# A change to a kernel

A Trainium2 kernel in raw Bass. Each change is traced through the code before it is run; then its result is given, and at the end why.

## The inputs

From the reference program:

~~~python
kernel_name = 'mk_perceiver_d1_seqx_r4_7b1e54'
~~~

The reference program's inputs, by name, type and shape:

~~~text
x: float32 [32, 32, 256]
ctx_1024: float32 [32, 257, 256]
mask_1x1xSxS2_ik1: int32 [1, 1, 32, 257]
L0_xattn_Wq: float32 [256, 256]
L0_xattn_bq: float32 [256]
L0_xattn_Wk: float32 [256, 256]
L0_xattn_bk: float32 [256]
L0_xattn_Wv: float32 [256, 256]
L0_xattn_bv: float32 [256]
L0_xattn_Wo: float32 [256, 256]
L0_xattn_bo: float32 [256]
L0_attn_W_Q: float32 [256, 256]
L0_attn_W_K: float32 [256, 256]
L0_attn_W_V: float32 [256, 256]
L0_attn_W_O: float32 [256, 256]
L0_ffn_router_w: float32 [256, 8]
L0_ffn_w0_kernel: float32 [8, 256, 1368]
L0_ffn_w1_kernel: float32 [8, 256, 1368]
L0_ffn_wo_kernel: float32 [8, 1368, 256]
~~~

## The kernel

This version passes the check below. Parts that the changes do not touch are left out, as marked.

~~~python
from contextlib import ExitStack
import concourse.bass as bass
from concourse import mybir
F32 = mybir.dt.float32
F32R = mybir.dt.float32r
I32 = mybir.dt.int32
ALU = mybir.AluOpType
ACT = mybir.ActivationFunctionType
X = mybir.AxisListType.X
P = 128
B, S, D = 32, 32, 256
SC = 257
NH, DH = 16, 16
KH = D // P
BT = P // S
TT = B // BT
HG = P // S
G = NH // HG
E, CAP = 8, 32
# ... lines 20 to 22 left out
WF = 3
SP_ = SL // P
EPS = 1e-5
# ... lines 26 to 28 left out
MASKED = -1e20
HP = 2
NC_ = 128 + 128 + 16 + 8 + 8 + 128 + HP + 8 + 256
EARLY = 5
PICK, PLACE = 8, 5
def constants():
    import numpy as np
    p = np.arange(P)
    ident = np.eye(P)
    before = (p[:, None] < p[None, :])
# ... lines 39 to 44 left out
    slot = np.broadcast_to(np.arange(E * CAP) - E * CAP, (P, E * CAP))
    parts = [ident, before, np.repeat(cos, 2, 1), sin, -sin, np.tile(causal, (1, BT)), block, expert, slot]
    table = np.concatenate([np.asarray(t, np.float32) for t in parts], 1)
# ... lines 48 to 52 left out
def program(nc, stack, x, ctx_in, mask, weights, xbq, xbk, xbv, xbo, router, w0, w1, wo, table, out):
    def sb(name, shape, dt=F32, scope=stack):
        return scope.enter_context(nc.sbuf_tensor(name, shape, dt))
    def f(ap):
        return ap.bitcast(F32)
    tab = sb("tab", [P, NC_])
# ... lines 59 to 62 left out
    ident, before = column(P), column(P)
# ... lines 64 to 66 left out
    half = sb("half", [P, TT])
    zero = sb("zero", [P, E])
    WT_hi = sb("WT_hi", [P, 8, KH, D], F32R)
    WT_lo = sb("WT_lo", [P, 8, KH, D], F32R)
    x_sb = sb("x_sb", [P, TT, D])
    last_prob = sb("last_prob", [P, TT, NH, 2])
# ... lines 73 to 86 stand in the diff
    early = ExitStack()
    mask_i = sb("mask_i", [P, SC], I32, early)
    mask_add = sb("mask_add", [P, SC], scope=early)
    QT = sb("QT", [P, KH, TT * P], scope=early)
# ... lines 91 to 107 stand in the diff
    ctxT_lo = sb("ctxT_lo", [P, 2, KH, 2 * P], F32R, early)
    KT = sb("KT", [P, 2, KH, SC + 1], scope=early)
    Qb = sb("Qb", [P, 2, KH, HP, S], scope=early)
    Sc = sb("Sc", [P, 2, G, SC + 1], scope=early)
    Pr = sb("Pr", [P, 2, G, SC + 1], scope=early)
# ... lines 113 to 118 left out
    ln_bn = {w: sb("ln_bn" + w, [P, 6], scope=early) for w in "bc"}
    ln_mv = {w: sb("ln_mv" + w, [P, 2], scope=early) for w in "bc"}
# ... lines 121 to 127 stand in the diff
    qTb = sb("qTb", [P, KH, BT, HP, S], scope=early)
    sc2 = sb("sc2", [P, G, BT, S], scope=early)
    pr2 = sb("pr2", [P, G, BT, S], scope=early)
# ... lines 131 to 135 left out
    both_ = sb("both", [P, 2, EARLY, E], scope=early)
# ... lines 137 to 142 left out
    Vm = sb("Vm", [P, 2, NH // HP, 6 * DH], scope=early)
    PTd = sb("PTd", [P, G, HG, BT, S], scope=early)
# ... lines 145 to 153 left out
    Y = sb("Y", [P, TT, 2, D])
    fin = sb("fin", [P, 4, D])
# ... lines 156 to 162 stand in the diff
        p_ready p_inv p_normed v_zero pt_made pt0_ready pt1_ready o_made
        a_last a_lT_made a_lT a_sum a_oT_hi a_oT_lo a_wo_made a_x1
# ... lines 165 to 171 left out
    sm = {n: stack.enter_context(nc.semaphore(n)) for n in names}
    x_in = [stack.enter_context(nc.semaphore(f"x_in{i}")) for i in range(TT // 2)]
    w_in = [stack.enter_context(nc.semaphore(f"w_in{i}")) for i in range(8)]
    stats_moved = [stack.enter_context(nc.semaphore(f"stats_moved{i}")) for i in range(2)]
    ctx_in_sem = [stack.enter_context(nc.semaphore(f"ctx_in{i}")) for i in range(4)]
# ... lines 177 to 179 left out
        return min(P, HF - t * P)
    def product3(pe, dst, a_hi, a_lo, b_hi, b_lo, first, last):
# ... lines 182 to 195 stand in the diff
        for c, (t0, t1) in enumerate(CH):
            if t == t0:
                eng.wait_ge(raw_in[c], 16 * RAW_DMAS[c] * (e + 1))
    def exists(n, count):
        return not isinstance(n, int) or 0 <= n < count
# ... lines 201 to 206 left out
    def halves(ap):
        return ap.rearrange("p (k n) -> p k n", k=KH)
# ... lines 209 to 218 left out
    def inputs_of(t):
        return (bk[0], bk[1]) if t % 2 else (bk[5], bk[2])
    crossed_T = bk[7][:, D:2 * D]
    def spare(t):
        at_ = SC + 1 if not isinstance(t, int) or t < TT - 2 else 2 * P if t == TT - 2 else 3 * P
        return bank[:, 0:G, at_:at_ + P]
# ... lines 225 to 230 stand in the diff
        def run(eng):
            for j in range(3):
                step(j)
            with eng.Fori(3, TT - 1) as j:
# ... lines 235 to 237 left out
    def wait_freed(eng, name, half_, n, ring):
        eng.wait_ge(sm[name], max(NT * half_ + n - ring + 1, 0) + 1)
    ALL = E * HT
    def place(m):
        return divmod(m, NT)
# ... lines 243 to 264 stand in the diff
                dst = bias_raw[KH * i:KH * i + KH, :].rearrange("c (r x) -> c r x", r=HG)
# ... lines 266 to 278 stand in the diff
            sp.wait_ge(sm["p_normed"], b + 1)
            t = b // BT if isinstance(b, int) else (b - r) // BT
# ... lines 281 to 302 stand in the diff
            for c, (t0, t1) in enumerate(CH):
                if not first:
                    for s in ("split_act", "split_dve", "split_pool"):
                        sp.wait_ge(sm[s], HT * (e - 1) + t1 + 1)
                a, z = t0 * P, min(t1 * P, HF)
                for n, w in enumerate((w0, w1)):
                    src = w[bass.ds(e, 1), :, a:z] if not first else w[e:e + 1, :, a:z]
                    sp.dma_start(raw01[:, n, :, a:z], src.rearrange("a (k p) n -> p (a k) n", p=P)).then_inc(raw_in[c], 16)
                full = z // P * P
                src = wo[bass.ds(e, 1), a:full, :] if not first else wo[e:e + 1, a:full, :]
                sp.dma_start(raw2[:, t0:full // P, :], src.rearrange("a (t p) n -> p (a t) n", p=P)).then_inc(raw_in[c], 16)
                if full < z:
                    src = wo[bass.ds(e, 1), full:z, :] if not first else wo[e:e + 1, full:z, :]
                    sp.dma_start(raw2[0:z - full, HT - 1, :], src.rearrange("a p n -> p (a n)")).then_inc(raw_in[c], 16)
        sp.wait_ge(sm["o_made"], B)
        for moved in stats_moved:
            sp.wait_ge(moved, 16 * HG * B // 2)
# ... lines 320 to 323 left out
        for j in range(TT):
            sp.wait_ge(sm["fin_done"], j + 1)
            sp.dma_start(out_v[:, j, :], fin[:, j % 4, :]).then_inc(sm["out_done"], 16)
        sp.wait_ge(sm["out_done"], 16 * TT)
# ... lines 328 to 335 stand in the diff
                last = pe.transpose(dst[:, 0:3 * KH], bias_raw[:, :], ident[0:3 * KH, 0:3 * KH])
            elif kind == "w":
                pe.wait_ge(w_in[i], weight_in(i))
                for k in range(KH):
                    for o in range(KH):
# ... lines 341 to 359 stand in the diff
                    last = pe.transpose(dst[:, k * B:(k + 1) * B], last_raw[:, k * P:(k + 1) * P], ident[0:B, 0:B])
            elif kind == "kl":
                pe.wait_ge(sm["first_act"], n)
                pe.wait_ge(sm["first_dve"], sum(by_dve[:n]))
                for t in range(KH):
                    for k in range(KH):
                        last = product3(pe, dst[:, t * B:(t + 1) * B], WT_hi[:, 1, k, t * P:(t + 1) * P],
# ... lines 367 to 378 stand in the diff
            pe.wait_ge(ctx_in_sem[r], landed)
            if beyond(b, 4):
                pe.wait_ge(sm["pt1_ready"], b - 3)
            elif b > 0:
# ... lines 383 to 388 left out
            last.then_inc(sm["ctx_turned"], 1)
# ... lines 390 to 402 left out
        def values(b, r):
            if not exists(b, B):
                return
            pe.wait_ge(sm["k_ready"], b + 1)
            for t in range(2):
                for k in range(KH):
                    last = product3(pe, bk[5][:, t * D:(t + 1) * D], ctxT_hi[:, r % 2, k, t * P:(t + 1) * P],
                                    ctxT_lo[:, r % 2, k, t * P:(t + 1) * P], WT_hi[:, 2, k, :], WT_lo[:, 2, k, :],
                                    k == 0, k == KH - 1)
            last.then_inc(sm["v_made"], 1)
# ... lines 413 to 428 left out
        def turn_probs(b, r, t):
# ... lines 430 to 436 left out
            else:
                turned = min(b + 4, B) if isinstance(b, int) else b + 4
# ... lines 439 to 443 left out
            for g in range(G):
                dst = spare(0)[:, g, :] if t == 0 else bk[4][:, g * P:(g + 1) * P]
                last = pe.transpose(dst, Pr[:, r % 2, g, t * P:(t + 1) * P], ident)
            last.then_inc(sm["pt_made"], 1)
        def outputs(b, r, t):
# ... lines 449 to 455 left out
            if isinstance(b, int) and b == 0:
                pe.wait_ge(sm["w_lo"], 4)
# ... lines 458 to 471 left out
        def turn_weight(i):
            pe.wait_ge(w_in[i], weight_in(i))
            if i >= WF + 2:
                pe.wait_ge(sm["w_lo"], i - WF - 1)
            for k in range(KH):
                for o in range(KH):
                    last = pe.transpose(bk[(6, 7)[(i - WF) % 2]][:, k * D + o * P:k * D + (o + 1) * P],
                                        w_raw[:, i, o, k * P:(k + 1) * P], ident)
            last.then_inc(sm["w_made"], 1)
        def turn_last(t):
            if not exists(t, TT):
# ... lines 483 to 489 stand in the diff
                pe.wait_ge(sm["b_kT"], t)
                pe.wait_ge(sm["b_qT"], t)
            for k in range(KH):
                last = pe.transpose(last_at(t)[:, k * P:(k + 1) * P], Ot[:, k * P:(k + 1) * P], ident)
# ... lines 494 to 595 left out
        def turn_router(t):
# ... lines 597 to 599 left out
            for k in range(KH):
                last = pe.transpose(back(t)[:, k * P:(k + 1) * P], y2[:, k * P:(k + 1) * P], ident)
            last.then_inc(sm["c_yT_made"], 1)
        def logits(t):
            if not exists(t, TT):
                return
            pe.wait_ge(sm["c_yT"], t + 1)
# ... lines 607 to 620 stand in the diff
                elif u == 1:
                    scores(j - 2)
                elif u == 3:
# ... lines 624 to 629 stand in the diff
                outputs(b - 2, (u - 2) % 4, j - 3 if u < 3 else -1)
                if u > 0:
# ... lines 632 to 643 left out
                    turn_router(j - 3)
                elif u == 1:
# ... lines 646 to 654 stand in the diff
            n = (t1 - t0) * E
# ... lines 656 to 768 left out
        for t in range(TT):
            for k in range(2):
                last = pe.matmul(bk[t][:, 0:D], CT[:, t, k, :], Y[:, t, k, :], start=k == 0, stop=k == 1)
# ... lines 772 to 796 stand in the diff
            ac.activation(WT_hi[:, i, :, :], halves(bk[(6, 7)[(i - WF) % 2]]), ACT.Copy).then_inc(sm["w_hi"], 1)
        def split_ctx(b, r):
            if not exists(b, B):
                return
            ac.wait_ge(sm["ctx_turned"], b + 1)
            if beyond(b, 2):
                ac.wait_ge(sm["v_made"], b - 1)
            ac.activation(ctxT_hi[:, r % 2, :, :], halves(bk[4]), ACT.Copy).then_inc(sm["ctx_hi"], 1)
        def keep_keys(b, r):
# ... lines 806 to 810 left out
            for t in range(KH):
                last = ac.activation(KT[:, r % 2, t, 0:2 * P], bk[5][:, t * D:(t + 1) * D], ACT.Identity,
                                     bias=bk_col[:, t:t + 1])
            last.then_inc(sm["k_ready"], 1)
        def keep_values(b, r):
            if not exists(b, B):
                return
            ac.wait_ge(sm["v_made"], b + 1)
            if beyond(b, 4):
                ac.wait_ge(sm["o_made"], b - 3)
            else:
                ac.wait_ge(sm["v_zero"], 1)
            dst = V[:, r].rearrange("p t m x -> p (t m) x").rearrange("p m (a d) -> p m a d", d=DH)[:, :, 0::2, :]
            ac.activation(dst, bk[5].rearrange("p (m a d) -> p m a d", a=HP, d=DH), ACT.Copy).then_inc(sm["v_ready"], 1)
        def exps(b, r, gs):
            if not exists(b, B):
                return
            for g in gs:
                ac.wait_ge(sm["s_read"], 4 * b + g + 1)
                if g == 0 and beyond(b, 2):
                    ac.wait_ge(sm["pt_made"], 2 * b - 2)
                    ac.wait_ge(stats_moved[r % 2], 8 * HG * (b - r % 2))
# ... lines 833 to 868 left out
        def keep_self_values(t):
            if exists(t, TT):
                ac.wait_ge(sm["diag_zero"], 1)
# ... lines 872 to 898 left out
        def spread_probs(t):
            if not exists(t, TT):
                return
            ac.wait_ge(sm["diag_zero"], 1)
# ... lines 903 to 905 left out
            for b in range(2):
# ... lines 907 to 919 stand in the diff
                    split_norm(j - 1)
                exps(b, u, (0,))
                if u == 2:
# ... lines 923 to 928 stand in the diff
                    spread_probs(j - 2)
# ... lines 930 to 935 left out
                if u == 1:
                    self_exp(j - 2)
# ... lines 938 to 948 stand in the diff
                return
# ... lines 950 to 956 left out
        def keep_expert(half_, q):
            ac.wait_ge(sm["y_made"], done(half_, HT * q + HT - 1))
            for g in range(2):
                dst = Y[q * CAP:(q + 1) * CAP, g::4, one(half_), :].rearrange("p h a n -> p (h a) n")
# ... lines 961 to 1011 left out
        for m in range(ALL):
# ... lines 1013 to 1016 left out
            ac.activation(act[0:w, m % RH, :], bk[m % RH][0:w, 0:SL], ACT.Gelu_apprx_tanh).then_inc(sm["gelu_done"], 1)
# ... lines 1018 to 1020 left out
            ac.activation(hid_hi[0:w, m % RW, :], hid[0:w, m % RH, :], ACT.Copy).then_inc(sm["hhi_done"], 1)
# ... lines 1022 to 1024 left out
    @block_.vector
    def _(ve):
# ... lines 1027 to 1069 stand in the diff
              .then_inc(sm["w_lo"], 1)
        def split_ctx(b, r):
# ... lines 1072 to 1078 left out
        def maxima(b, r, pair, t):
# ... lines 1080 to 1084 left out
            for q in range(2):
# ... lines 1086 to 1089 left out
                ve.tensor_tensor_reduce(Sc[:, r % 2, g, 0:SC], bk[g][:, 0:SC], mask_add[:, :], -0.25, 3e38,
                                        ALU.add, ALU.min, nmax[:, r % 2, g:g + 1]).then_inc(sm["s_read"], 1)
        def invert_sums(b, r):
# ... lines 1093 to 1098 left out
            ve.reciprocal(rinv[:, r % 2, :], Pr[:, r % 2, :, SC]).then_inc(sm["p_inv"], 1)
        def keep_probs(b, r):
# ... lines 1101 to 1105 left out
            ve.tensor_copy(PT[:, r % 2, 1, :, :], bk[4].rearrange("p (g n) -> p g n", g=G)).then_inc(sm["pt1_ready"], 1)
# ... lines 1107 to 1121 left out
        def add_and_norm(t, who, part):
            if not exists(t, TT):
                return
            made, src, dst = ("a_wo_made", front(t), y1) if who == "b" else ("b_wo_made", back(t), y2)
# ... lines 1126 to 1156 left out
        def rotate(t):
# ... lines 1158 to 1163 left out
            turned = qk[:, :].rearrange("p (h d) -> p h d", d=DH)
# ... lines 1165 to 1237 left out
        def choose_early(c):
# ... lines 1239 to 1244 left out
            src = (share, rest)[c]
# ... lines 1246 to 1273 left out
        def choose(t):
            ve.wait_ge(sm["r_neg"], t - EARLY + 1)
            first, last = lowest[:, 0, one(t)], lowest[:, 1, one(t)]
# ... lines 1277 to 1287 left out
            ve.tensor_scalar(tile_of(chosen[:, 1], t), expert_no, last, None, ALU.is_equal).then_inc(sm["r_chosen"], 1)
# ... lines 1289 to 1291 left out
        def slots_of(t):
# ... lines 1293 to 1303 left out
            both = lambda a: a[:, :, one(t)].rearrange("p c a -> p (c a)")
# ... lines 1305 to 1308 left out
        def weigh(t):
            follow_ = (lambda n, ins: follow(t, n, ins)) if t >= EARLY else (lambda n, ins: step_on(ins))
            if t > 0:
                ve.wait_ge(sm["r_weighed"], t)
            ve.tensor_scalar(second[:, :], slot_no, slot_of[:, 1, one(t)], gate[:, 1, one(t)], ALU.is_equal, ALU.mult)
# ... lines 1314 to 1321 stand in the diff
                b = 4 * j + u
                invert_sums(b - 1, (u - 1) % 4)
# ... lines 1324 to 1331 left out
                elif u == 2:
                    split_cross(j - 1)
                    add_probs(j - 2)
                elif u == 3:
# ... lines 1336 to 1341 stand in the diff
                if u == 1:
                    shift_scores(j - 2)
                elif u == 2:
# ... lines 1345 to 1348 left out
                elif u == 3:
                    rotate(j - 1)
# ... lines 1351 to 1356 stand in the diff
        pipeline(step)(ve)
        def disperse(t):
# ... lines 1359 to 1361 left out
            ve.tensor_scalar(disp[:, t % 2, :], C_all[:, t, :], 0.0, None, ALU.not_equal).then_inc(sm["r_disp"], 1)
        def normalise_last():
            ve.wait_ge(sm["p_inv"], B)
            r = (B - 1) % 2
            ve.tensor_tensor(Pr[:, r, :, 0:SC], Pr[:, r, :, 0:SC], rinv[:, r, :].unsqueeze(2).broadcast_to([P, G, SC]),
                             ALU.mult).then_inc(sm["p_normed"], 1)
        def add_rotated(t):
            ve.wait_ge(sm["b_sin"], t + 1)
            ve.tensor_tensor(qk[:, :], qk[:, :], qk_s[:, :, :].rearrange("p h d -> p (h d)"), ALU.add).then_inc(sm["b_rope"], 1)
# ... lines 1371 to 1445 left out
        def keep_expert(half_, q):
            ve.wait_ge(sm["y_made"], done(half_, HT * q + HT - 1))
            for g in range(2, 4):
                dst = Y[q * CAP:(q + 1) * CAP, g::4, one(half_), :].rearrange("p h a n -> p (h a) n")
# ... lines 1450 to 1473 left out
        for j in range(TT):
            ve.wait_ge(sm["comb_made"], j + 1)
            if j >= 4:
                ve.wait_ge(sm["out_done"], 16 * 4)
# ... lines 1478 to 1493 stand in the diff
            if beyond(b, 2):
                po.wait_ge(sm["s_made"], b - 1)
            for_b = slice(b * S, (b + 1) * S) if isinstance(b, int) else bass.ds(b * S, S)
            po.tensor_tensor(Qb[:, r % 2, :, :, :], QT[:, :, for_b].unsqueeze(2).broadcast_to([P, KH, HP, S]),
                             block.unsqueeze(1).unsqueeze(3).broadcast_to([P, KH, HP, S]), ALU.mult)\
              .then_inc(sm["qb_ready"], 1)
            po.tensor_copy(KT[:, r % 2, :, 2 * P:SC], KLT[:, :, one(b)]).then_inc(sm["kl_ready"], 1)
        def by_head(ap):
            return ap.rearrange("p (h d) -> p h d", d=DH)
        def finish_cross(t):
# ... lines 1504 to 1507 left out
            if isinstance(t, int) and t == 0:
                po.wait_ge(sm["vl_in"], 16 * TT)
            for moved in stats_moved:
                po.wait_ge(moved, 8 * HG * (BT * t + BT))
            prob = last_prob[:, one(t), :, 0].rearrange("p a h -> p (a h)")
            po.tensor_tensor(by_head(Ot[:, :]), by_head(tile_of(VL_all, t)), prob.unsqueeze(2).broadcast_to([P, NH, DH]),
                             ALU.mult).then_inc(sm["a_last"], 1)
        def normalise(b, r):
# ... lines 1516 to 1518 left out
            po.tensor_tensor(Pr[:, r % 2, :, 0:SC], Pr[:, r % 2, :, 0:SC], rinv[:, r % 2, :].unsqueeze(2).broadcast_to([P, G, SC]),
                             ALU.mult).then_inc(sm["p_normed"], 1)
        def rotate(t):
# ... lines 1522 to 1525 left out
            po.tensor_tensor(qk[:, :], qk[:, :], qk_s[:, :, :].rearrange("p h d -> p (h d)"), ALU.add).then_inc(sm["b_rope"], 1)
        def scale_probs(t):
# ... lines 1528 to 1531 left out
            po.tensor_tensor(probs, probs, inv2[:, :].unsqueeze(2).broadcast_to([P, NH, S]), ALU.mult).then_inc(sm["b_pn"], 1)
        def power(t, who):
# ... lines 1534 to 1536 left out
            po.tensor_tensor(ln_r[who][:, :], ln_mv[who][:, 1:2], half[:, 0:1], ALU.pow).then_inc(sm[who + "_r"], 1)
        def keep_normed(t):
# ... lines 1539 to 1541 left out
            po.sem_inc(sm["turns_po"], 1)
            po.tensor_copy(tile_of(y_hi, t), y2[:, :]).then_inc(sm["c_rounded"], 1)
# ... lines 1544 to 1556 stand in the diff
                elif u == 2:
                    scale_probs(j - 2)
                    power(j - 1, "b")
                elif u == 3:
# ... lines 1561 to 1605 left out
~~~

## The check

Each version is built for the chip and then run in the instruction-level simulator with its race detector on. The run must end, and the outputs must be finite and agree with the reference within bounds. A version can fail by a data race, a semaphore race, a deadlock, NaN or inf, wrong values, a read of memory that it has not written, or a refusal by the build. The simulator fills memory that was never written with NaN and refuses most reads of bytes that still belong to an earlier tile.

## Change 1, to the kernel above

~~~diff
--- before.py
+++ after.py
@@ -73,14 +73,33 @@
     crossed = ExitStack()
     VL_all = sb("VL_all", [P, TT, D], scope=crossed)
     crossed.close()
-    y_hi, y_lo = sb("y_hi", [P, TT, D], F32R), sb("y_lo", [P, TT, D], F32R)
+    y_hi = sb("y_hi", [P, TT, D], F32R)
+    turned = ExitStack()
+    xnT_hi = [sb("xnT_hi0", [P, KH, TT // 2 * P], F32R, turned)]
+    xnT_lo = [sb("xnT_lo0", [P, KH, TT // 2 * P], F32R, turned)]
+    turned.close()
+    y_lo = sb("y_lo", [P, TT, D], F32R)
     bias_col = sb("bias_col", [P, 3 * KH])
     bq_col, bk_col, bv_col = (bias_col[:, KH * i:KH * i + KH] for i in range(3))
     bo_row = sb("bo_row", [P, D])
     router_sb = sb("router_sb", [P, KH, E])
+    opening = ExitStack()
+    xn = [sb("xn0", [P, TT // 2, D], scope=opening)]
+    bias_raw = sb("bias_raw", [3 * KH, P], scope=opening)
+    bn = sb("bn", [P, TT, 6], scope=opening)
+    mv = sb("mv", [P, TT, 2], scope=opening)
+    rstd = sb("rstd", [P, TT], scope=opening)
+    last_raw = sb("last_raw", [B, D], scope=opening)
+    lastT_hi = sb("lastT_hi", [P, KH, B], F32R, opening)
+    lastT_lo = sb("lastT_lo", [P, KH, B], F32R, opening)
+    vl = sb("vl", [B, D], scope=opening)
+    opening.close()
     C_all = sb("C_all", [P, TT, E * CAP])
     attended = ExitStack()
     V = sb("V", [P, 4, 2, NH // HP, 3 * DH], scope=attended)
+    xn += [sb("xn1", [P, TT // 2, D], scope=attended)]
+    xnT_hi += [sb("xnT_hi1", [P, KH, TT // 2 * P], F32R, attended)]
+    xnT_lo += [sb("xnT_lo1", [P, KH, TT // 2 * P], F32R, attended)]
     attended.close()
     XT_hi = sb("XT_hi", [P, KH, E, SL], F32R)
     XT_lo = sb("XT_lo", [P, KH, E, SL], F32R)
@@ -91,17 +110,7 @@
     KLT = sb("KLT", [P, KH, B], scope=early)
     ctx_raw = sb("ctx_raw", [P, 4, KH, D], scope=early)
     prep = ExitStack()
-    bias_raw = sb("bias_raw", [3 * KH, P], scope=prep)
-    xn = sb("xn", [P, TT, D], scope=prep)
-    bn = sb("bn", [P, TT, 6], scope=prep)
-    mv = sb("mv", [P, TT, 2], scope=prep)
-    rstd = sb("rstd", [P, TT], scope=prep)
-    xnT_hi = sb("xnT_hi", [P, KH, TT * P], F32R, prep)
-    xnT_lo = sb("xnT_lo", [P, KH, TT * P], F32R, prep)
-    last_raw = sb("last_raw", [B, D], scope=prep)
-    lastT_hi = sb("lastT_hi", [P, KH, B], F32R, prep)
-    lastT_lo = sb("lastT_lo", [P, KH, B], F32R, prep)
-    sb("before_w_raw", [P, 2 * KH * B * (S - 1)], scope=prep)
+    sb("before_w_raw", [P, 10696], scope=prep)
     w_raw = sb("w_raw", [P, 8, KH, D], scope=prep)
     prep.close()
     ctxT_hi = sb("ctxT_hi", [P, 2, KH, 2 * P], F32R, early)
@@ -121,7 +130,6 @@
     ln_r = {w: sb("ln_r" + w, [P, 1], scope=early) for w in "bc"}
     y1, y2 = sb("y1", [P, D], scope=early), sb("y2", [P, D], scope=early)
     yT_hi, yT_lo = sb("yT_hi", [P, KH, P], F32R, early), sb("yT_lo", [P, KH, P], F32R, early)
-    vl = C_all[0:B, 0, :]
     qk_s = sb("qk_s", [P, 2 * NH, DH], scope=early)
     qk = sb("qk", [P, 2 * D], scope=early)
     kT = sb("kT", [P, KH, P], scope=early)
@@ -156,7 +164,7 @@
     bank = stack.enter_context(nc.psum_tensor("bank", [P, 8, 512], F32))
     bk = [bank[:, i, :] for i in range(8)]
     vl_rows = nc.dram_tensor("vl_rows", (B, D), F32, kind="Internal").ap()
-    names = """const_in vl_out vl_in bias_in bo_in last_in w_made w_hi w_lo router_in mask_in xbo_done
+    names = """const_in table_in lx_made lx_hi lx_lo lq_made lq_kept vl_out vl_in bias_in bo_in last_in w_made w_hi w_lo router_in mask_in xbo_done
         ones_set maskb_set ln1_stats ln1_var ln1_rstd ln1_done
         first_made first_act first_dve
         ctx_turned ctx_hi ctx_lo k_made v_made k_ready kl_ready v_ready qb_ready s_made s_read
@@ -182,14 +190,17 @@
         pe.matmul(dst, a_hi, b_lo, start=first, stop=False)
         pe.matmul(dst, a_lo, b_hi, start=False, stop=False)
         return pe.matmul(dst, a_hi, b_hi, start=False, stop=last)
-    slots = [("bias", 0)] + [("w", i) for i in range(WF)] + [("lastT", 0), ("kl", 0), ("vl", 0)]
-    slots += [("xT", c) for c in range(4)] + [("q", c) for c in range(4)]
+    slots = [("w", 0), ("w", 1), ("bias", 0), ("lastT", 0), ("xT", 0), ("xT", 1), ("w", 2), ("q", 0), ("q", 1), ("kl", 0), ("vl", 0)]
     by_dve = [k in ("w", "xT", "lastT") for k, _ in slots]
+    ROOM = (0, 1, 2, 3, 6, 7)
+    def slot_bank(n):
+        return bk[ROOM[n % len(ROOM)]]
+    def slot(kind, i):
+        return slots.index((kind, i))
     def free_slot(eng, n):
-        if n >= 8:
-            eng.wait_ge(sm["first_act"], n - 7)
-            if any(by_dve[:n - 7]):
-                eng.wait_ge(sm["first_dve"], sum(by_dve[:n - 7]))
+        if n >= len(ROOM):
+            eng.wait_ge(sm["first_act"], n - len(ROOM) + 1)
+            eng.wait_ge(sm["first_dve"], sum(by_dve[:n - len(ROOM) + 1]))
     NS = len(slots)
     RAW_DMAS = [3, 3, 4]
     def split_ready(eng, e, t):
@@ -225,6 +236,8 @@
     def values_of(t):
         return Vm[:, int(isinstance(t, int) and t == TT - 1)]
     BY_HEAD = (0, 1, 4, 5)
+    def late_tokens(j, u, part):
+        return {(0, 3, 0): (0,), (0, 3, 1): (1,), (1, 0, 0): (2,), (1, 0, 1): (3,)}.get((j, u, part), ()) if isinstance(j, int) else ()
     def late_weights(j, u):
         return {0: (3, 4), 1: (5, 6), 2: (7,)}.get(u, ()) if isinstance(j, int) and j == 0 else ()
     def pipeline(step):
@@ -243,22 +256,21 @@
     def done(half_, n):
         return NT * half_ + n + 2
     block_ = stack.enter_context(nc.Block())
+    def load_weight(eng, i):
+        if i in BY_HEAD:
+            src = weights[i].rearrange("(r c x) n -> c r x n", r=HG, c=KH)
+            for c in range(KH):
+                eng.dma_start(w_raw[:, i, c, :], src[c]).then_inc(w_in[i], 16)
+        else:
+            eng.dma_start(w_raw[:, i, :, :], weights[i].rearrange("(o p) n -> p o n", p=P)).then_inc(w_in[i], 16)
     @block_.sync
     def _(sp):
-        def load_weight(i):
-            if i in BY_HEAD:
-                src = weights[i].rearrange("(r c x) n -> c r x n", r=HG, c=KH)
-                for c in range(KH):
-                    sp.dma_start(w_raw[:, i, c, :], src[c]).then_inc(w_in[i], 16)
-            else:
-                sp.dma_start(w_raw[:, i, :, :], weights[i].rearrange("(o p) n -> p o n", p=P)).then_inc(w_in[i], 16)
-        sp.dma_start(tab[:, :], table).then_inc(sm["const_in"], 16)
+        sp.dma_start(tab[:, 0:P], table[:, 0:P]).then_inc(sm["const_in"], 16)
         x_v = x.rearrange("(j b) s d -> (b s) j d", b=BT)
-        for i in range(TT // 2):
+        def load_x(i):
             sp.dma_start(x_sb[:, 2 * i:2 * i + 2, :], x_v[:, 2 * i:2 * i + 2, :]).then_inc(x_in[i], 16)
-        for i in range(WF):
-            load_weight(i)
-        sp.dma_start(last_raw[:, :], ctx_in[:, SC - 1, :]).then_inc(sm["last_in"], 16)
+        load_x(0)
+        load_x(1)
         for i, vec in enumerate((xbq, xbk, xbv)):
             if i < 2:
                 src = vec.rearrange("(r c x) -> c r x", r=HG, c=KH)
@@ -266,13 +278,15 @@
             else:
                 src, dst = vec.rearrange("(k p) -> k p", p=P), bias_raw[KH * i:KH * i + KH, :]
             sp.dma_start(dst, src).then_inc(sm["bias_in"], 16)
-        def load_ctx(j, first):
+        def first_ctx(b):
+            src = ctx_in[b:b + 1, 0:2 * P, :].rearrange("a (t p) d -> p (a t) d", p=P)
+            sp.dma_start(ctx_raw[:, b, :, :], src).then_inc(ctx_in_sem[b], 16)
+        def load_ctx(j):
             for u in range(4):
                 b = 4 * j + u
                 if beyond(b, 6):
                     move_stats(b - 6, (u - 6) % 4)
-                if not first:
-                    sp.wait_ge(sm["ctx_turned"], b - 3)
+                sp.wait_ge(sm["ctx_turned"], b - 3)
                 src = ctx_in[bass.ds(b, 1), 0:2 * P, :] if not isinstance(b, int) else ctx_in[b:b + 1, 0:2 * P, :]
                 sp.dma_start(ctx_raw[:, u, :, :], src.rearrange("a (t p) d -> p (a t) d", p=P)).then_inc(ctx_in_sem[u], 16)
         def move_stats(b, r):
@@ -281,22 +295,29 @@
             rows = last_prob[r * S:(r + 1) * S, one(t)].rearrange("p a h k -> p (a h) k").rearrange("p (g h) k -> p g h k", h=HG)
             for h in range(HG):
                 sp.dma_start(rows[:, :, h, :], Pr[h * S:(h + 1) * S, r % 2, :, SC - 1:SC + 1]).then_inc(stats_moved[r % 2], 16)
-        load_ctx(0, True)
-        sp.dma_start(bo_row[:, :], xbo.rearrange("(a n) -> a n", a=1).broadcast_to([P, D])).then_inc(sm["bo_in"], 16)
+        first_ctx(0)
+        sp.dma_start(last_raw[:, :], ctx_in[:, SC - 1, :]).then_inc(sm["last_in"], 16)
+        sp.dma_start(tab[:, P:NC_], table[:, P:NC_]).then_inc(sm["table_in"], 16)
+        first_ctx(1)
         for h in range(HG):
             sp.dma_start(mask_i[h * S:(h + 1) * S, :], mask[0, 0]).then_inc(sm["mask_in"], 16)
+        load_x(2)
+        load_x(3)
+        first_ctx(2)
+        first_ctx(3)
+        sp.dma_start(bo_row[:, :], xbo.rearrange("(a n) -> a n", a=1).broadcast_to([P, D])).then_inc(sm["bo_in"], 16)
         for i in range(WF, 8):
-            load_weight(i)
+            load_weight(sp, i)
         sp.dma_start(router_sb[:, :, :], router.rearrange("(k p) e -> p k e", p=P)).then_inc(sm["router_in"], 16)
-        sp.wait_ge(sm["first_act"], 1 + [k for k, _ in slots].index("vl"))
-        sp.dma_start(vl_rows, vl).then_inc(sm["vl_out"], 16)
+        sp.wait_ge(sm["first_act"], slot("vl", 0) + 1)
+        sp.dma_start(vl_rows, vl[:, :]).then_inc(sm["vl_out"], 16)
         sp.wait_ge(sm["vl_out"], 16)
         for j in range(TT):
             src = vl_rows[BT * j:BT * j + BT, :].unsqueeze(1).broadcast_to([BT, S, D])
             sp.dma_start(VL_all[:, j, :], src).then_inc(sm["vl_in"], 16)
-        load_ctx(1, False)
+        load_ctx(1)
         with sp.Fori(2, TT) as j:
-            load_ctx(j, False)
+            load_ctx(j)
         for b in range(B - 6, B):
             move_stats(b, b % 4)
         def load_expert(e, first):
@@ -328,8 +349,9 @@
     @block_.tensor
     def _(pe):
         pe.wait_ge(sm["const_in"], 16)
-        for n, (kind, i) in enumerate(slots):
-            dst = bk[n % 8]
+        def prepare(n):
+            kind, i = slots[n]
+            dst = slot_bank(n)
             free_slot(pe, n)
             if kind == "bias":
                 pe.wait_ge(sm["bias_in"], 48)
@@ -341,19 +363,11 @@
                         last = pe.transpose(dst[:, k * D + o * P:k * D + (o + 1) * P],
                                             w_raw[:, i, o, k * P:(k + 1) * P], ident)
             elif kind == "xT":
-                pe.wait_ge(sm["ln1_done"], 2 * i + 2)
-                for k in range(KH):
-                    for j in range(2):
-                        last = pe.transpose(dst[:, k * D + j * P:k * D + (j + 1) * P],
-                                            xn[:, 2 * i + j, k * P:(k + 1) * P], ident)
+                last = turn_tokens(i, dst)
             elif kind == "q":
-                t, n0 = i // 2, i % 2 * 512
-                if i == 0:
-                    pe.wait_ge(sm["first_act"], n)
-                    pe.wait_ge(sm["first_dve"], sum(by_dve[:n]))
-                for k in range(KH):
-                    last = product3(pe, dst, WT_hi[:, 0, k, t * P:(t + 1) * P], WT_lo[:, 0, k, t * P:(t + 1) * P],
-                                    xnT_hi[:, k, n0:n0 + 512], xnT_lo[:, k, n0:n0 + 512], k == 0, k == KH - 1)
+                pe.wait_ge(sm["first_act"], slot("xT", 1) + 1)
+                pe.wait_ge(sm["first_dve"], sum(by_dve[:slot("xT", 1) + 1]))
+                last = queries(0, i, dst)
             elif kind == "lastT":
                 pe.wait_ge(sm["last_in"], 16)
                 for k in range(KH):
@@ -367,12 +381,34 @@
                                         WT_lo[:, 1, k, t * P:(t + 1) * P], lastT_hi[:, k, :], lastT_lo[:, k, :],
                                         k == 0, k == KH - 1)
             elif kind == "vl":
+                pe.wait_ge(sm["first_act"], n)
+                pe.wait_ge(sm["first_dve"], sum(by_dve[:n]))
                 for k in range(KH):
                     last = product3(pe, dst[0:B, 0:D], lastT_hi[:, k, :], lastT_lo[:, k, :], WT_hi[:, 2, k, :],
                                     WT_lo[:, 2, k, :], k == 0, k == KH - 1)
             last.then_inc(sm["first_made"], 1)
-        pe.wait_ge(sm["first_act"], NS)
-        pe.wait_ge(sm["first_dve"], sum(by_dve))
+        def turn_tokens(i, dst):
+            pe.wait_ge(sm["ln1_done"], 2 * i + 2)
+            for k in range(KH):
+                for j in range(2):
+                    last = pe.transpose(dst[:, k * D + j * P:k * D + (j + 1) * P],
+                                        xn[i // 2][:, 2 * (i % 2) + j, k * P:(k + 1) * P], ident)
+            return last
+        def queries(part, t, dst):
+            for k in range(KH):
+                last = product3(pe, dst, WT_hi[:, 0, k, t * P:(t + 1) * P], WT_lo[:, 0, k, t * P:(t + 1) * P],
+                                xnT_hi[part][:, k, :], xnT_lo[part][:, k, :], k == 0, k == KH - 1)
+            return last
+        def late(n):
+            pe.wait_ge(sm["w_lo"], 8 - WF)
+            if n < 2:
+                pe.wait_ge(sm["lx_lo"], n)
+                turn_tokens(2 + n, bk[6]).then_inc(sm["lx_made"], 1)
+            else:
+                pe.wait_ge(sm["lx_hi"], 2)
+                pe.wait_ge(sm["lx_lo"], 2)
+                pe.wait_ge(sm["lq_kept"], n - 2)
+                queries(1, n - 2, bk[6]).then_inc(sm["lq_made"], 1)
         def turn_ctx(b, r, landed):
             if not exists(b, B):
                 return
@@ -483,7 +519,7 @@
                 return
             pe.wait_ge(sm["a_last"], t + 1)
             if isinstance(t, int) and t == 0:
-                pe.wait_ge(sm["w_lo"], 8 - WF)
+                pe.wait_ge(sm["lq_kept"], 2)
             if isinstance(t, int) and t == TT - 1:
                 pe.wait_ge(sm["v_ready"], B)
             elif beyond(t, 1):
@@ -607,14 +643,24 @@
             for k in range(KH):
                 last = pe.matmul(back(t)[:, 0:E], yTf[:, k, :], router_sb[:, k, :], start=k == 0, stop=k == KH - 1)
             last.then_inc(sm["c_logits_made"], 1)
+        for n in range(2):
+            prepare(n)
         turn_ctx(0, 0, 16)
+        for n in range(2, slot("w", 2) + 1):
+            prepare(n)
         keys(0, 0)
-        values(0, 0)
+        for n in range(slot("q", 0), slot("vl", 0)):
+            prepare(n)
         turn_ctx(1, 1, 16)
+        prepare(slot("vl", 0))
+        pe.wait_ge(sm["first_act"], NS)
+        pe.wait_ge(sm["first_dve"], sum(by_dve))
         def step(j):
             for u in range(4):
                 b = 4 * j + u
                 energies(b, u)
+                if isinstance(j, int) and b == 0:
+                    values(0, 0)
                 if u == 0:
                     project_self(j - 2, True)
                     project_out(j - 3)
@@ -624,6 +670,8 @@
                     turn_self_probs(j - 2)
                     turn_norm(j - 1)
                 turn_ctx(b + 2, (u + 2) % 4, 16 * (j + 1 + (u + 2) // 4))
+                for n in late_tokens(j, u, 0):
+                    late(n)
                 if u == 0:
                     keys(b + 1, (u + 1) % 4)
                     turn_qk(j - 2)
@@ -646,9 +694,11 @@
                     turn_last(j - 1)
                 elif u == 3:
                     self_outputs(j - 2)
-                values(b + 1, (u + 1) % 4)
                 for i in late_weights(j, u):
                     turn_weight(i)
+                for n in late_tokens(j, u, 1):
+                    late(n)
+                values(b + 1, (u + 1) % 4)
         pipeline(step)(pe)
         pe.sem_inc(sm["h_made"], 1)
         def positions(t0, t1):
@@ -772,25 +822,27 @@
             last.then_inc(sm["comb_made"], 1)
     @block_.scalar
     def _(ac):
-        for n, (kind, i) in enumerate(slots):
-            src = bk[n % 8]
+        for i in range(WF):
+            load_weight(ac, i)
+        def prepare(n):
+            kind, i = slots[n]
+            src = slot_bank(n)
             ac.wait_ge(sm["first_made"], n + 1)
             if kind == "bias":
                 last = ac.activation(bias_col[:, :], src[:, 0:3 * KH], ACT.Copy)
             elif kind == "w":
                 last = ac.activation(WT_hi[:, i, :, :], src.rearrange("p (k n) -> p k n", k=KH), ACT.Copy)
             elif kind == "xT":
-                last = ac.activation(xnT_hi[:, :, i * D:(i + 1) * D], src.rearrange("p (k n) -> p k n", k=KH), ACT.Copy)
+                last = ac.activation(xnT_hi[0][:, :, i * D:(i + 1) * D], src.rearrange("p (k n) -> p k n", k=KH), ACT.Copy)
             elif kind == "q":
-                t, n0 = i // 2, i % 2 * 512
-                last = ac.activation(QT[:, t, n0:n0 + 512], src, ACT.Identity, bias=bq_col[:, t:t + 1])
+                last = ac.activation(QT[:, i, 0:512], src, ACT.Identity, bias=bq_col[:, i:i + 1])
             elif kind == "lastT":
                 last = ac.activation(lastT_hi[:, :, :], src[:, 0:KH * B].rearrange("p (k b) -> p k b", k=KH), ACT.Copy)
             elif kind == "kl":
                 for t in range(KH):
                     last = ac.activation(KLT[:, t, :], src[:, t * B:(t + 1) * B], ACT.Identity, bias=bk_col[:, t:t + 1])
             elif kind == "vl":
-                last = ac.activation(vl, src[0:B, 0:D], ACT.Copy)
+                last = ac.activation(vl[:, :], src[0:B, 0:D], ACT.Copy)
             last.then_inc(sm["first_act"], 1)
         def split_weight(i):
             ac.wait_ge(sm["w_made"], i - WF + 1)
@@ -907,13 +959,28 @@
                 last = ac.activation(PTd[b * S:(b + 1) * S, :, :, b, :],
                                      spare(t)[b * S:(b + 1) * S].rearrange("p g (h s) -> p g h s", s=S), ACT.Copy)
             last.then_inc(sm["b_pT_act"], 1)
+        def late(n):
+            if n < 2:
+                ac.wait_ge(sm["lx_made"], n + 1)
+                ac.activation(xnT_hi[1][:, :, n * D:(n + 1) * D], halves(bk[6]), ACT.Copy).then_inc(sm["lx_hi"], 1)
+            else:
+                ac.wait_ge(sm["lq_made"], n - 1)
+                ac.activation(QT[:, n - 2, 512:1024], bk[6], ACT.Identity, bias=bq_col[:, n - 2:n - 1]).then_inc(sm["lq_kept"], 1)
+        for n in range(2):
+            prepare(n)
         split_ctx(0, 0)
+        for n in range(2, slot("w", 2) + 1):
+            prepare(n)
         keep_keys(0, 0)
-        keep_values(0, 0)
+        for n in range(slot("q", 0), slot("vl", 0)):
+            prepare(n)
         split_ctx(1, 1)
+        prepare(slot("vl", 0))
         def step(j):
             for u in range(4):
                 b = 4 * j + u
+                if isinstance(j, int) and b == 0:
+                    keep_values(0, 0)
                 if u == 0:
                     keep_self_values(j - 2)
                 elif u == 3:
@@ -923,6 +990,8 @@
                     split_cross(j - 1)
                 split_ctx(b + 2, u)
                 exps(b, u, (1, 2, 3))
+                for n in late_tokens(j, u, 0):
+                    late(n)
                 if u == 0:
                     keep_self_keys(j - 2)
                 elif u == 3:
@@ -938,11 +1007,13 @@
                     keep_last(j - 1)
                 if u == 3:
                     split_self(j - 2)
+                for i in late_weights(j, u):
+                    split_weight(i)
+                for n in late_tokens(j, u, 1):
+                    late(n)
                 keep_values(b + 1, (u + 1) % 4)
                 if u == 2 and isinstance(j, int) and j == TT - 1:
                     early_exp()
-                for i in late_weights(j, u):
-                    split_weight(i)
         pipeline(step)(ac)
         def split(half_, n):
             if half_ >= E // EQ:
@@ -1027,43 +1098,47 @@
         ve.memset(ones[:, :], 1.0)
         ve.memset(zero[:, :], 0.0)
         ve.memset(half[:, :], -0.5).then_inc(sm["ones_set"], 1)
-        ve.memset(V[:, :, :, :, :], 0.0).then_inc(sm["v_zero"], 1)
-        ve.memset(PTd[:, :, :, :, :], 0.0)
-        ve.memset(Vm[:, :, :, :], 0.0).then_inc(sm["diag_zero"], 1)
-        def low(n, kind, i):
+        def low(n):
+            kind, i = slots[n]
             ve.wait_ge(sm["first_act"], n + 1)
-            src = bk[n % 8]
+            src = slot_bank(n)
             if kind == "w":
                 hi, lo = WT_hi[:, i, :, :], WT_lo[:, i, :, :]
             elif kind == "xT":
-                hi, lo = xnT_hi[:, :, i * D:(i + 1) * D], xnT_lo[:, :, i * D:(i + 1) * D]
+                hi, lo = xnT_hi[0][:, :, i * D:(i + 1) * D], xnT_lo[0][:, :, i * D:(i + 1) * D]
             if kind == "lastT":
                 hi, lo = lastT_hi[:, :, :], lastT_lo[:, :, :]
                 src = src[:, 0:KH * B].rearrange("p (k b) -> p k b", k=KH)
             else:
                 src = halves(src)
             ve.tensor_tensor(lo, src, f(hi), ALU.subtract).then_inc(sm["first_dve"], 1)
-        for j in range(TT):
-            if j % 2 == 0:
-                ve.wait_ge(x_in[j // 2], 16)
-            ve.bn_stats(bn[:, j, :], x_sb[:, j, :]).then_inc(sm["ln1_stats"], 1)
-        ve.wait_ge(sm["ln1_stats"], TT)
-        for j in range(TT):
-            ve.bn_aggr(mv[:, j, :], bn[:, j, :]).then_inc(sm["ln1_stats"], 1)
-        ve.wait_ge(sm["ln1_stats"], 2 * TT)
-        ve.tensor_scalar(mv[:, :, 1], mv[:, :, 1], EPS, None, ALU.add).then_inc(sm["ln1_var"], 1)
-        for n, (kind, i) in enumerate(slots):
-            if kind in ("w", "lastT"):
-                low(n, kind, i)
-        ve.wait_ge(sm["ln1_rstd"], 1)
-        for j in range(TT):
-            ve.tensor_scalar(xn[:, j, :], x_sb[:, j, :], mv[:, j, 0:1], rstd[:, j:j + 1], ALU.subtract, ALU.mult)\
-              .then_inc(sm["ln1_done"], 1)
-        for n, (kind, i) in enumerate(slots):
-            if kind == "xT":
-                low(n, kind, i)
-        ve.wait_ge(sm["mask_in"], 64)
-        ve.tensor_scalar(mask_add[:, :], mask_i[:, :], 0.0, MASKED * 4.0, ALU.is_equal, ALU.mult).then_inc(sm["maskb_set"], 1)
+        def statistics(part):
+            tiles = range(TT // 2 * part, TT // 2 * (part + 1))
+            for j in tiles:
+                if j % 2 == 0:
+                    ve.wait_ge(x_in[j // 2], 16)
+                ve.bn_stats(bn[:, j, :], x_sb[:, j, :]).then_inc(sm["ln1_stats"], 1)
+            ve.wait_ge(sm["ln1_stats"], TT * part + TT // 2)
+            for j in tiles:
+                ve.bn_aggr(mv[:, j, :], bn[:, j, :]).then_inc(sm["ln1_stats"], 1)
+            ve.wait_ge(sm["ln1_stats"], TT * part + TT)
+            both = mv[:, tiles[0]:tiles[-1] + 1, 1]
+            ve.tensor_scalar(both, both, EPS, None, ALU.add).then_inc(sm["ln1_var"], 1)
+        def norm_tokens(part):
+            ve.wait_ge(sm["ln1_rstd"], part + 1)
+            for n in range(TT // 2):
+                j = TT // 2 * part + n
+                ve.tensor_scalar(xn[part][:, n, :], x_sb[:, j, :], mv[:, j, 0:1], rstd[:, j:j + 1], ALU.subtract, ALU.mult)\
+                  .then_inc(sm["ln1_done"], 1)
+        def set_mask():
+            ve.wait_ge(sm["mask_in"], 64)
+            ve.wait_ge(sm["table_in"], 16)
+            ve.tensor_scalar(mask_add[:, :], mask_i[:, :], 0.0, MASKED * 4.0, ALU.is_equal, ALU.mult).then_inc(sm["maskb_set"], 1)
+        def late(n):
+            if n < 2:
+                ve.wait_ge(sm["lx_hi"], n + 1)
+                ve.tensor_tensor(xnT_lo[1][:, :, n * D:(n + 1) * D], halves(bk[6]), f(xnT_hi[1][:, :, n * D:(n + 1) * D]),
+                                 ALU.subtract).then_inc(sm["lx_lo"], 1)
         def split_weight(i):
             ve.wait_ge(sm["w_hi"], i - WF + 1)
             ve.tensor_tensor(WT_lo[:, i, :, :], halves(bk[(6, 7)[(i - WF) % 2]]), f(WT_hi[:, i, :, :]), ALU.subtract)\
@@ -1314,8 +1389,19 @@
             follow_(5, ve.tensor_scalar(tile_of(C_all, t), slot_no, slot_of[:, 0, one(t)], gate[:, 0, one(t)],
                                         ALU.is_equal, ALU.mult))
             ve.tensor_tensor(tile_of(C_all, t), tile_of(C_all, t), second[:, :], ALU.add).then_inc(sm["r_weighed"], 1)
+        statistics(0)
+        low(slot("w", 0))
+        low(slot("w", 1))
+        norm_tokens(0)
         split_ctx(0, 0)
+        low(slot("lastT", 0))
+        low(slot("xT", 0))
+        low(slot("xT", 1))
+        low(slot("w", 2))
+        statistics(1)
+        set_mask()
         split_ctx(1, 1)
+        norm_tokens(1)
         ve.wait_ge(sm["maskb_set"], 1)
         def step(j):
             for u in range(4):
@@ -1336,6 +1422,8 @@
                     split_norm(j - 1)
                     spread_probs(j - 2)
                 split_ctx(b + 2, u)
+                for n in late_tokens(j, u, 0):
+                    late(n)
                 if u == 0:
                     add_and_norm(j - 3, "c", 1)
                     spread_queries(j - 2)
@@ -1351,6 +1439,8 @@
                     split_self(j - 2)
                 for i in late_weights(j, u):
                     split_weight(i)
+                for n in late_tokens(j, u, 1):
+                    late(n)
                 if isinstance(j, int) and j == TT - 1:
                     if u == 2:
                         shift_early()
@@ -1478,16 +1568,22 @@
             ve.tensor_tensor(fin[:, j % 4, :], bk[j][:, 0:D], x_sb[:, j, :], ALU.add).then_inc(sm["fin_done"], 1)
     @block_.gpsimd
     def _(po):
+        po.memset(V[:, :, :, :, :], 0.0).then_inc(sm["v_zero"], 1)
         po.wait_ge(sm["ones_set"], 1)
-        po.wait_ge(sm["ln1_var"], 1)
-        po.tensor_tensor(rstd[:, :], mv[:, :, 1], half[:, :], ALU.pow).then_inc(sm["ln1_rstd"], 1)
-        po.wait_ge(sm["const_in"], 16)
-        po.wait_ge(sm["bo_in"], 16)
-        po.wait_ge(sm["ln1_done"], TT)
-        for j in range(TT):
-            po.tensor_tensor(x_sb[:, j, :], x_sb[:, j, :], bo_row[:, :], ALU.add).then_inc(sm["xbo_done"], 1)
-        po.wait_ge(sm["first_act"], NS)
-        po.wait_ge(sm["first_dve"], sum(by_dve))
+        for part in range(2):
+            tiles = slice(TT // 2 * part, TT // 2 * (part + 1))
+            po.wait_ge(sm["ln1_var"], part + 1)
+            po.tensor_tensor(rstd[:, tiles], mv[:, tiles, 1], half[:, tiles], ALU.pow).then_inc(sm["ln1_rstd"], 1)
+            if part == 0:
+                po.memset(PTd[:, :, :, :, :], 0.0)
+                po.memset(Vm[:, :, :, :], 0.0).then_inc(sm["diag_zero"], 1)
+        po.wait_ge(sm["table_in"], 16)
+        po.wait_ge(sm["first_act"], slot("kl", 0) + 1)
+        def add_bias(u):
+            po.wait_ge(sm["bo_in"], 16)
+            po.wait_ge(sm["ln1_done"], TT)
+            for j in (2 * u, 2 * u + 1):
+                po.tensor_tensor(x_sb[:, j, :], x_sb[:, j, :], bo_row[:, :], ALU.add).then_inc(sm["xbo_done"], 1)
         def spread(b, r):
             if not exists(b, B):
                 return
@@ -1544,13 +1640,17 @@
             po.wait_ge(sm["c_rounded"], t + 1)
             po.tensor_tensor(tile_of(y_lo, t), y2[:, :], f(tile_of(y_hi, t)), ALU.subtract).then_inc(sm["c_kept"], 1)
         spread(0, 0)
-        po.wait_ge(sm["xbo_done"], TT)
         def step(j):
             for u in range(4):
                 spread(4 * j + u + 1, (u + 1) % 4)
                 if u == 1:
                     finish_cross(j - 1)
                 normalise(4 * j + u - 1, (u - 1) % 4)
+                if isinstance(j, int) and j == 0:
+                    add_bias(u)
+                elif isinstance(j, int) and j == 1 and u == 0:
+                    po.wait_ge(sm["xbo_done"], TT)
+                    po.wait_ge(sm["lq_kept"], 2)
                 if u == 0:
                     power(j - 3, "c")
                     keep_normed(j - 3)
~~~

### Trace

1. Hunks in order.
- Allocation: `xnT_hi0`/`xnT_lo0` go under `y_lo`, an `opening` scope under `C_all`, and `xn1`, `xnT_*1` after `V` under `XT_hi`/`XT_lo`. `before_w_raw` becomes one filler.
- `vl` becomes its own buffer.
- New semaphores: table_in, lx_*, lq_*.
- `slots` shrinks to 11, over banks 0,1,2,3,6,7; `late_tokens` is added.
- SP reorders its loads; ACT loads weights 0..2.
- PE, ACT and DVE interleave `prepare`/`low` with the first context turns; the second half of the tokens goes to `late`, in bank 6.
- DVE statistics and normalisation are split in two. Pool takes the memsets of V, PTd and Vm, and `add_bias`.

2. Space. The filler is 10696*4 = 42784 bytes. The old prep list was 512+8192+192+64+32+8192+8192+1024+256+256+15872 = 42784, so `w_raw` keeps its place. `turned` is 8192 bytes, equal to `y_lo`. `opening` is 4096+512+192+64+32+1024+256+256+1024 = 7456, inside `C_all`'s 8192. `attended` is 12288+3*4096 = 24576. The line setting SL is left out; E experts with TT*CAP = 256 slots each give XT_hi+XT_lo = 32768, which covers it. The aliasing writers (`keep_normed`, `weigh`, XT) come at j-3 or later. No growth.

3. Slots and banks. n=0..10 is w0,w1,bias,lastT,xT0,xT1,w2,q0,q1,kl,vl in banks 0,1,2,3,6,7,0,1,2,3,6. `free_slot` at n=6 waits first_act>=1 and first_dve>=1; at n=10, 5 and 4. DVE order is w0,w1,lastT,xT0,xT1,w2, which is slot order, so its counts name the right slots. `turn_ctx` uses bk[4] and keys/values bk[5], outside ROOM. Before `energies(0)` enters banks 0..3, PE waits `first_act` NS and all six `first_dve`.

4. Statistics counts. Part 0 waits 4 after four bn_stats and 8 after four bn_aggr; part 1 waits 12 and 16. Pool's pow waits ln1_var 1, then 2; `norm_tokens(part)` waits ln1_rstd part+1. `add_bias` rewrites `x_sb` only after ln1_done 8, so reading and rewriting `x_sb` are ordered.

5. Does PE's `keys(0, 0)` see WT 1, now that the NS wait comes later? The wait lines of `keys` are left out; it must need ctx_hi and ctx_lo at 1 for its own operands. ACT's `split_ctx(0, 0)` follows `prepare(1)`, and DVE's follows `low(slot("w", 1))`. The Trainium skill's PSUM page calls both queues strict FIFO and says engine-attached updates fire on completion, so those increments cover WT_hi[1] and WT_lo[1].

6. Does ACT's `keep_keys(0, 0)` see `bias_col`? It reads `bias=bk_col[:, t:t + 1]`. The writer is now `prepare(2)` on ACT: `ac.activation(bias_col[:, :], ...)`, raising first_act to 3. A wait meeting first_act>=3 must lie on the path to `keep_keys(0, 0)`. ACT's waits between are first_made 4,5,6,7 and the left-out one, which needs k_made 1.
PE before `keys(0, 0)`: `prepare(2)` waits bias_in; `prepare(3)` last_in; `prepare(4)` and `prepare(5)` ln1_done 2 and 4; `prepare(6)` first_act>=1. DVE before `norm_tokens(0)` and `split_ctx(0, 0)` waited first_act>=1 and >=2 only; `low(slot("lastT", 0))`, which waits first_act>=4, stands after `split_ctx(0, 0)`. The highest first_act on the path is 2, one short of the bias.

7. Does the old order supply that wait elsewhere? The removed lines `pe.wait_ge(sm["first_act"], NS)` and its first_dve partner stood before `keys(0, 0)`, so k_made then followed bias completion. They now stand after `prepare(slot("vl", 0))`. The q slots are safe: PE waits `slot("xT", 1) + 1` = 6. kl waits 9. Only `keep_keys(0, 0)` lost its cover; ACT's issue order alone remains, with `prepare(3)` to `prepare(6)` between.
The skill's VectorE page reports a ScalarE accumulator output read stale as the next operation's scale, and says an intervening DVE op removes the DVE hazard. So silicon may well be right with four ACT operations between, but no semaphore orders this pair. The kernel itself waits on its own engine for such pairs: `ve.wait_ge(sm["maskb_set"], 1)` guards mask_add with other DVE work between, and `r_weighed` guards `second`.

8. Late path. At j=0,u=3, `late(0)` waits w_lo 5, so bank 6 is released by weight 7; `late(1)` waits lx_lo 1. At j=1,u=0, `late(2)` waits lx_hi and lx_lo 2, `late(3)` lq_kept 1. ACT and DVE run `late(n)` at matching places, after s_read and split_ctx work fed by PE instructions issued earlier. `turn_last(0)` waits lq_kept 2 before a later bank use. Pool waits lq_kept 2 at j=1, after `normalise(3)` and `spread(5)`, which cover what PE needs from Pool up to `late(3)`; spread reaches token 512 only at b=16. No cycle appears.

9. Values and weights. `values(0, 0)` follows `energies(0)`; `keep_values(0, 0)` opens ACT's step, so keys(1) can get bk[5] back. ACT's `split_weight` moves ahead of `keep_values`, matching PE's `turn_weight` ahead of `values`; `turn_weight(5)` waits w_lo 1, which DVE supplies in u=0.

10. Memsets on Pool. V is covered by `v_zero`. PTd and Vm precede part 1's pow on Pool; each Q7 core takes instructions in order, so ln1_rstd 2, awaited by DVE's `norm_tokens(1)`, covers DVE's later PTd writes, and ACT waits diag_zero.

11. Table halves. `const_in` covers columns 0:128, the identity used by PE. DVE waits table_in in `set_mask`, Pool before spread. `vl` leaves by DMA after first_act 11. These orders close.

12. Weighing. Banks, space, counts and the late path close. What stays open is the ACT write of `bias_col` in slot 2 against the ACT read in `keep_keys(0, 0)`: nothing printed orders them beyond issue order, because the covering waits moved behind it. It is the same on every schedule, and the first thing a detector that demands completion would meet. If the detector takes ACT's own order as enough, the remainder should run correctly. Forecast: more likely a data race on `bias_col`, with a pass as the alternative.

Verdict before the run: it fails with a data race (chance of passing: 45 in 100).

### Result

The version failed with a data race.

~~~text
RaceCondition: Single-core race (core 0)
READ(bias_col) without proper synchronization with prior op WRITE(bias_col) which is Activation instruction #9, but this READ is only synchronized with Activation instructions through #8.
Prior Instruction I-5380 : ACT Activation wait:S[first_made]>=3 out=[dt.float32@bias_col_set:[[6, 128], [1, 6]]] in=[dt.float32@bank_set+1024:[[4096, 128], [1, 6]], 0, 1, 0] func=ActivationFunctionType.Copy  update:S[first_act]++1
Current Instruction I-5390 : ACT Activation wait:S[k_made]>=1 out=[dt.float32@KT_set:[[1032, 128], [1, 256]]] in=[dt.float32@bank_set+2560:[[4096, 128], [1, 256]], dt.float32@bias_col_set+2:[[6, 128], [1, 1]], 1, 0] func=ActivationFunctionType.Identity 
~~~

## Trying a fix

Step 6 found this: ACT #9 is slot 2's write of `bias_col`, `first_act` 3, while `keep_keys(0, 0)`, waiting `k_made` 1, is covered only through #8, `split_ctx(0, 0)`. ACT must wait for that third increment just before the read; PE's moved waits can stay.

~~~diff
--- before.py
+++ after.py
@@ -972,4 +972,5 @@
         for n in range(2, slot("w", 2) + 1):
             prepare(n)
+        ac.wait_ge(sm["first_act"], slot("bias", 0) + 1)
         keep_keys(0, 0)
         for n in range(slot("q", 0), slot("vl", 0)):
~~~

The wait for `first_act` 3 names completion of the bias write. Its three increments are issued earlier on ACT, so it cannot deadlock, and increments 4 to 7 come after the counted ones. Later readers of `bias_col` on ACT inherit the order. No count or space total changes. The remaining risk is a second race hidden behind the first, in the late path or in left-out lines; a pass is likely. Chance of passing: 84 in 100.

The patched version passed the check.

The run confirms that the wait before `keep_keys(0, 0)` closes the reported race and that no other fault shows in the simulator; the patched version was not run on a chip. The patch cures the fault. It makes ACT wait for its own bias write, which is already issued, and keeps every interleaving of the change. The same wait on PE just before its `keys(0, 0)` would also serve, through `k_made`.

## Why change 1 failed

The message's wording decides the case: an operation on ACT is covered only through the last ACT instruction that a wait or an explicit drain has reached, so issue order on ACT does not count as completion.

In the passing kernel `pe.wait_ge(sm["first_act"], NS)` stood before the first context turn, so `k_made` implied the bias write.

Chip harm is unclear. The Trainium skill's VectorE page measures a ScalarE accumulator output read stale as the next operation's scale; here four ACT preparations stand between.

The trace in hindsight. The forecast was right. Step 6 decided it, and step 7 found the cover that was lost.

Step 6 leaned on the unprinted waits of `keys`; the message fits its reading. Step 2 rested on a left-out SL.

The result settles the doubt on whether the detector takes ACT's own order as enough: it does not. With only the one wait added the patched version passed, so the space, bank, late-path and memset closings met no objection in the simulator.

To carry over. When a blanket wait is moved later so that phases can interleave, list every early access it covered, including those on the writer's own engine, and for each find the last instruction of the other party that its remaining waits, on any semaphore, prove complete.
